# A change to a kernel

A Trainium2 kernel in raw Bass. Each change is traced through the code before it is run; then its result is given, and at the end why.

## The inputs

From the reference program:

~~~python
kernel_name = 'mk_cond_seq_d1_seqx_r2_45b632'
~~~

The reference program's inputs, by name, type and shape:

~~~text
x: float32 [2, 2048, 512]
cond_1024: float32 [2, 512]
L0_cond_Wqkv: float32 [512, 1536]
L0_cond_Wproj: float32 [512, 512]
L0_cond_bproj: float32 [512]
L0_cond_W1: float32 [512, 2048]
L0_cond_b1: float32 [2048]
L0_cond_W2: float32 [2048, 512]
L0_cond_b2: float32 [512]
L0_cond_g1: float32 [512]
L0_cond_be1: float32 [512]
L0_cond_g2: float32 [512]
L0_cond_be2: float32 [512]
L0_cond_Wada: float32 [512, 3072]
L0_cond_bada: float32 [3072]
~~~

## The kernel

This version passes the check below. Parts that the changes do not touch are left out, as marked.

~~~python
from contextlib import ExitStack
import concourse.bass as bass
from concourse import mybir
F32 = mybir.dt.float32
F32R = mybir.dt.float32r
BF16 = mybir.dt.bfloat16
ACT = mybir.ActivationFunctionType
ALU = mybir.AluOpType
AX = mybir.AxisListType
P = 128
BATCH, SEQ, D = 2, 2048, 512
HEADS, HD = 16, 32
HID = 4 * D
TOK = BATCH * SEQ
KT = D // P
HT = HID // P
CH = 512
NCH = TOK // CH
TT = CH // P
GH = P // HD
NG = BATCH * HEADS // GH
# ... lines 22 to 27 left out
V_BADA, V_G1, V_BE1, V_G2, V_BE2, V_B1 = 0, 24, 28, 32, 36, 40
V_ROWS = 56
M_SHA, M_SCA, M_GTA, M_SHM, M_SCM, M_GTM = 0, 4, 8, 12, 16, 20
def raw(ap):
    return ap.bitcast(F32)
def terms(a_hi, a_lo, b_hi, b_lo):
    return ((a_hi, b_hi), (a_lo, b_hi), (a_hi, b_lo))
def await_count(eng, carrier, sem, value):
    eng.wait_ge(sem, value)
    eng.sem_inc(carrier, 1)
class Common:
    def __init__(self, nc, ctx):
        def sb(name, shape, dt=F32):
            return ctx.enter_context(nc.sbuf_tensor(name, shape, dt))
        def dram(name, shape):
            return nc.dram_tensor(name, shape, F32, kind="Internal").ap()
# ... lines 44 to 46 left out
        self.vcol = sb("vcol", [P, V_ROWS])
# ... lines 48 to 50 left out
        self.aff2 = sb("aff2", [P, BATCH, 2, KT])
# ... lines 52 to 55 left out
        self.x2 = dram("x2_scratch", (TOK, D))
        self.xm2 = dram("xm2_scratch", (D, TOK))
        self.gates = dram("gate_scratch", (2 * BATCH * KT, P))
        self.o_stored = [ctx.enter_context(nc.semaphore(f"b_o_stored{u}")) for u in range(2)]
        with ExitStack() as staged:
            self.xn = staged.enter_context(nc.sbuf_tensor("xn", [P, TT, D], F32))
            self.y32 = staged.enter_context(nc.sbuf_tensor("y32", [P, 2, CH], F32))
        self.gate = sb("gate", [P, 2, BATCH, D])
        self.gbias = sb("gbias", [P, BATCH, D])
# ... lines 65 to 67 left out
        def sb(name, shape, dt=F32):
            return ctx.enter_context(nc.sbuf_tensor(name, shape, dt))
        def over(*parts):
            with ExitStack() as staged:
                return [staged.enter_context(nc.sbuf_tensor(name, shape, dt)) for name, shape, dt in parts]
        self.w_raw, self.ada, _, self.st_v, self.xs = over(
            ("w_raw", [P, KT, 3 * D], F32), ("ada", [P, KT, 2 * D], F32), ("rest_of_qx", [P, 4 * CH], F32),
            ("st_v", [P, TT, D], F32), ("xs", [P, 2, TT, D], F32))
        self.mod_raw, self.mod_acc = over(("mod_raw", [P, KT, KT, D], F32), ("mod_acc", [P, KT, BATCH, D], F32))
        at = over(*((f"{n}{b}", [P, KT, D], F32R) for b in range(BATCH) for n in ("p_hi", "p_lo")),
                  ("o_hi0", [P, KT, CH], F32R), ("o_lo0", [P, KT, CH], F32R), ("p_raw", [P, KT, D], F32))
        self.p_hi, self.p_lo, self.o_hi, self.o_lo, self.p_raw = at[0:4:2], at[1:4:2], at[4], at[5], at[6]
        at = over(*((n, [P, KT, D], F32) for n in ("under_p_hi0", "p_full0", "under_p_hi1", "p_full1", "under_o_hi0", "o_in0")))
        self.p_full, self.o_in = at[1:4:2], at[5]
# ... lines 82 to 109 left out
        pos, _ = self.plan.steps[s]
# ... lines 111 to 127 left out
        self.batch = [[(pos, h, t, kc, min(CH, (c * TT + t + 1) * P - kc * CH))
                       for kc in range(c + 1)[::-1] for h in range(GH) for t in range(TT)]
                      for pos, c in enumerate(self.order)]
# ... lines 131 to 142 left out
        span, total, spent, at, passed = sum(weight.values()), sum(price), 0, 0, 0
# ... lines 144 to 160 left out
        first = [i for d, i in self.items_at[1] if not d]
# ... lines 162 to 164 left out
        at = 0
# ... lines 166 to 189 left out
    def norm(self, it):
        return not isinstance(it, int) and it[0] == "norm"
# ... lines 192 to 209 left out
    def through(self, pos, more=True):
# ... lines 211 to 220 left out
def phase_qkv(nc, K, E, L, x, cond, wada, bada, vecs, wqkv):
    with ExitStack() as ctx:
        def sb(name, shape, dt=F32):
            return ctx.enter_context(nc.sbuf_tensor(name, shape, dt))
        def pb(name, shape):
            return ctx.enter_context(nc.psum_tensor(name, shape, F32))
        def sem(name):
            return ctx.enter_context(nc.semaphore(name))
        NT = 3 * D // P
        w_raw, ada, xs, xn, y32, st_v = E.w_raw, E.ada, E.xs, K.xn, K.y32, E.st_v
# ... lines 231 to 235 left out
        xm_hi = sb("xm_hi", [P, 2, KT, CH], F32R)
        xm_lo = sb("xm_lo", [P, 2, KT, CH], F32R)
# ... lines 238 to 251 left out
        tp = [pb(f"tp{i}", [P, CH]) for i in range(2)]
        acc = [pb(f"acc{i}", [P, CH]) for i in range(4)]
# ... lines 254 to 260 left out
        w_loaded = [sem(f"a_w_loaded_{n}") for n in "qkv"]
        w_hi_ready = sem("a_w_hi_ready")
        w_split = [sem(f"a_w_split_{n}") for n in "qkv"]
# ... lines 264 to 266 left out
        x_loaded = [sem(f"a_x_loaded{u}") for u in range(2)]
# ... lines 268 to 271 left out
        tp_ready = sem("a_tp_ready")
        tp_free = sem("a_tp_free")
        xm_ready = sem("a_xm_ready")
        acc_ready = sem("a_acc_ready")
        acc_free = sem("a_acc_free")
# ... lines 277 to 294 left out
        held = sem("a_wait_carrier")
        held_dve = sem("a_dve_wait_carrier")
        block = ctx.enter_context(nc.Block())
# ... lines 298 to 331 left out
            def load_x(n, u):
                sp.dma_start(xs[:, u, :, :], x[n * CH:(n + 1) * CH, :].rearrange("(t p) d -> p t d", p=P)).then_inc(x_loaded[u], 16)
# ... lines 334 to 408 left out
        def _(act):
# ... lines 410 to 422 left out
            def std(n):
                act.wait_ge(var_ready, n + 1)
                nc.scalar.activation(sd[:, :], ve[:, :], ACT.Sqrt).then_inc(sd_ready, 1)
            def body(n, u, more):
# ... lines 427 to 451 left out
        def _(dve):
            links = [0]
            def link(ins):
                links[0] += 1
                ins.then_inc(first_chain, 1)
                dve.wait_ge(first_chain, links[0])
# ... lines 458 to 470 left out
            def statistics(n, u):
                dve.wait_ge(x_loaded[u], (n // 2) * 16 + 16)
                for t in range(TT):
                    ins = nc.vector.bn_stats(bst[:, t, :], xs[:, u, t, :])
                lk(n, 1, ins)
                for t in range(TT):
                    ins = nc.vector.bn_aggr(mv[:, t, :], bst[:, t, :])
                lk(n, 2, ins)
                nc.vector.tensor_scalar(ve[:, :], mv[:, :, 1], EPS, None, ALU.add).then_inc(var_ready, 1)
            def norm(n, u):
                at = [2]
# ... lines 482 to 492 left out
            def modulate(n, u, t):
                b = n // (NCH // BATCH)
                dve.wait_ge(tp_ready, n * KT + t + 1 + 1)
                nc.vector.tensor_scalar(y32[:, t % 2, :], tp[t % 2][:, :], aff(b, 0, t), aff(b, 1, t),
                                        ALU.mult, ALU.add).then_inc(tp_free, 1)
                dve.wait_ge(tp_free, n * KT + t + 1 + 2)
                nc.vector.tensor_copy(xm_hi[:, u, t, :], y32[:, t % 2, :]).then_inc(xm_ready, 1)
                dve.wait_ge(xm_ready, 2 * (n * KT + t) + 1)
                nc.vector.tensor_tensor(xm_lo[:, u, t, :], y32[:, t % 2, :], raw(xm_hi[:, u, t, :]),
                                        ALU.subtract).then_inc(xm_ready, 1)
# ... lines 503 to 529 left out
            def body(n, u, more):
# ... lines 531 to 560 left out
            def item(i):
                it, src = L.opening[i], mx[bank(i)]
# ... lines 563 to 617 left out
        def _(pe):
# ... lines 619 to 635 left out
            def turn(n, t):
                pe.wait_ge(tp_free, n * KT + t + 1)
                if t == 0:
                    pe.wait_ge(xn_ready, TT * (n + 1))
                for s in range(TT):
                    ins = nc.tensor.transpose(tp[t % 2][:, s * P:(s + 1) * P], xn[:, s, t * P:(t + 1) * P], K.ident[:, :])
                ins.then_inc(tp_ready, 1)
            def first_tiles():
                pe.wait_ge(acc_free, KT)
                pe.wait_ge(w_split[0], 1)
                for t in range(KT):
                    pe.wait_ge(xm_ready, 2 * (t + 1))
                    for j in range(KT):
                        cols = slice(j * P, (j + 1) * P)
# ... lines 650 to 655 left out
            def body(n, u, more):
# ... lines 657 to 659 left out
                for j in range(0 if n else KT, NT):
# ... lines 661 to 665 left out
                    for t in range(KT):
                        if j < 2 * KT:
                            cols = slice(j * P, (j + 1) * P)
                            ops = terms(w_hi[:, t, cols], w_lo[:, t, cols], xm_hi[:, u, t, :], xm_lo[:, u, t, :])
                        else:
                            cols = slice((j - 2 * KT) * P, (j - 2 * KT + 1) * P)
# ... lines 672 to 685 left out
            def modulation(m, part_of, b):
                if m == part_of == b == 0:
                    pe.wait_ge(mod_summed, KT * KT * BATCH)
                at = 2 * ((m * KT + part_of) * BATCH + b)
# ... lines 690 to 717 left out
def phase_attention(nc, K, E, L, wproj, bproj):
    ROWS, MROWS = 3 * HD, 3 * HD + 2
    BUF = 5
# ... lines 721 to 723 left out
    with ExitStack() as ctx:
        def sb(name, shape, dt=F32):
            return ctx.enter_context(nc.sbuf_tensor(name, shape, dt))
        def pb(name, shape):
            return ctx.enter_context(nc.psum_tensor(name, shape, F32))
        def sem(name):
            return ctx.enter_context(nc.semaphore(name))
# ... lines 731 to 767 left out
        o_stored = K.o_stored
# ... lines 769 to 774 left out
        gbias_ready = sem("b_gbias_ready")
# ... lines 776 to 778 left out
        held = sem("b_wait_carrier")
        held_dve = sem("b_dve_wait_carrier")
        held_pool = sem("b_pool_wait_carrier")
        block = ctx.enter_context(nc.Block())
# ... lines 783 to 796 left out
        def ready_count(g, n, more=True):
# ... lines 798 to 807 left out
        def _(sp):
            def place(g):
                return g // (HEADS // GH), g % (HEADS // GH)
            def load_k(g, u, kc):
                b, gg = place(g)
                cols = slice(kc * CH, (kc + 1) * CH)
# ... lines 814 to 860 left out
            def body(g, u, after, more):
# ... lines 862 to 911 left out
        def _(pool):
# ... lines 913 to 921 left out
            def add(g, s, more):
# ... lines 923 to 929 left out
                if L.sums[more].first_add(s):
                    pool.wait_ge(r_ready, r_count(g, 1 if pos == 2 else -1))
                    src = prob[:, (s - 1) % BUF, :, m:]
                else:
                    pool.wait_ge(pool_added, add_count(g, n))
                    src = dst
                nc.gpsimd.tensor_tensor(dst, src, prob[:, s % BUF, :, m:], ALU.add).then_inc(pool_added, 1)
            def body(g, u, after, more):
                for s in range(L.NS):
                    if s in L.selects:
                        select(g, s)
                    if s - 1 in L.sums[more].adds:
                        add(g, s - 1, more)
                if not more:
                    for t in range(KT):
                        pool.wait_ge(o_hi_ready, t + 1)
                        nc.gpsimd.tensor_tensor(E.o_lo[:, t, :], E.o_in[:, t, :], raw(E.o_hi[:, t, :]), ALU.subtract).then_inc(o_lo_ready, 1)
            per_group(nc.gpsimd, body)
        @block.scalar
        def _(act):
# ... lines 950 to 974 left out
            def body(g, u, after, more):
# ... lines 976 to 992 left out
        def _(dve):
# ... lines 994 to 997 left out
            def item(g, pre, ready, it, bank, spare):
# ... lines 999 to 1002 left out
                if kc == L.order[pos]:
                    await_count(dve, held_dve, mx_ready, ready + 1)
                    nc.vector.tensor_tensor_reduce(spare[:, 0:w], bank[:, 0:w], K.mask_row[:, CH - w:], 1.0, LOWEST,
                                                   ALU.add, ALU.max, most).then_inc(mx_free, 1)
# ... lines 1007 to 1009 left out
                if it is L.batch[pos][-1]:
# ... lines 1011 to 1013 left out
            def turn(g, ready, pos, bank):
                n = QC * g + pos
                dve.wait_ge(mx_ready, ready + 1)
                dve.wait_ge(m_stored, 32 * n + 32)
                m = bank[0:E.MROW, 0:P]
                nc.vector.tensor_scalar(m_hi[:, pos % 2, :], m, -1.0, None, ALU.mult).then_inc(m_ready, 1)
                dve.wait_ge(m_ready, 2 * n + 1)
                nc.vector.scalar_tensor_tensor(out=m_lo[:, pos % 2, :], in0=m, scalar=-1.0, in1=raw(m_hi[:, pos % 2, :]),
                                               op0=ALU.mult, op1=ALU.subtract).then_inc(m_ready, 1)
                dve.wait_ge(m_ready, 2 * n + 2)
                dve.sem_inc(mx_free, 1)
# ... lines 1025 to 1027 left out
            def normalise(g, pos, bank):
# ... lines 1029 to 1032 left out
                nc.vector.transpose(bank[:, :].rearrange("p (b i) -> p b i", i=SQ),
                                    r_inv[:, :, :].broadcast_to([P, CH // SQ, SQ])).then_inc(r_spread, 1)
# ... lines 1035 to 1037 left out
                nc.vector.tensor_tensor(o_sb[:, pos % 2, :], o_raw[:, pos % 2, :], bank[:, :], ALU.mult).then_inc(o_done, 1)
                dve.wait_ge(o_done, n + 1 + 2)
            def slot(g, d, i, pos_group, more):
                it, pre, bank = L.queue(more)[i], item_count(g + d, i), mx[i % RING]
                if not L.norm(it):
# ... lines 1043 to 1046 left out
                dve.sem_inc(mx_free, 1)
            def body(g, u, after, more):
# ... lines 1049 to 1061 left out
            def gate_weights():
                dve.wait_ge(gates_loaded, 16 * (1 + BATCH))
                dve.wait_ge(p_loaded, 16)
                for b in range(BATCH):
                    for t in range(KT):
                        ins = nc.vector.tensor_tensor(E.p_full[b][:, t, :], E.p_raw[:, t, :], K.gate[:, 0, b, :], ALU.mult)
                    ins.then_inc(p_ready, 1)
                nc.vector.tensor_tensor(K.gbias[:, :, :], K.gbias[:, :, :], K.gate[:, 0, :, :], ALU.mult).then_inc(gbias_ready, 1)
            def weights_low(b):
                dve.wait_ge(p_hi_ready, 2 * b + 2)
                nc.vector.tensor_tensor(E.p_lo[b][:, :, :], E.p_full[b][:, :, :], raw(E.p_hi[b][:, :, :]), ALU.subtract).then_inc(p_split, 1)
            dve.sem_inc(o_sb_free, 2)
            per_group(nc.vector, body)
        @block.tensor
        def _(pe):
            pe.sem_inc(st_ready, 1)
            pe.sem_inc(pv_done, BUF)
            def item(g, u, it, out, free):
# ... lines 1080 to 1085 left out
                if it is L.batch[pos][0]:
# ... lines 1087 to 1091 left out
            def stream_items(g, u, b, more, at):
                found = L.stream(b, more)
                for rank, (d, i) in enumerate(found):
                    it = L.queue(more)[i]
                    if L.slot(rank, len(found)) in at and not L.norm(it):
# ... lines 1097 to 1109 left out
            def product(g, u, s, more):
# ... lines 1111 to 1120 left out
                for h in range(GH):
                    rows = slice(h * HD, (h + 1) * HD)
# ... lines 1123 to 1134 left out
            def total(g, s, pos, more):
                if not L.sums[more].added(pos):
                    pe.wait_ge(pv_done, pv_count(g, s + 1))
                    pe.sem_inc(r_ready, 1)
# ... lines 1139 to 1145 left out
            def body(g, u, after, more):
# ... lines 1147 to 1158 left out
                        product(g, u, s, more)
            scores(0, 0, 0)
            pe.sem_inc(mx_ready, L.readied[True][L.early])
# ... lines 1162 to 1186 stand in the diff
        sd = sb("p_sd", [P, TT])
        rstd = sb("p_rstd", [P, TT])
# ... lines 1189 to 1194 stand in the diff
        hi_ready = sem("p_hi_ready")
        lo_ready = sem("p_lo_ready")
        xb_ready = sem("p_x_with_bias_ready")
        acc_ready = sem("p_acc_ready")
        x2_ready = sem("p_x2_ready")
        x2_stored = [sem(f"p_x2_stored{u}") for u in range(2)]
        var_ready = sem("p_var_ready")
        sd_ready = sem("p_sd_ready")
        xn_ready = sem("p_xn_ready")
# ... lines 1204 to 1212 stand in the diff
                b = batch(n)
                if b:
                    for u in range(2):
                        sp.wait_ge(K.o_stored[u], 16 * 2 * NG)
                cols = slice((n % (NCH // BATCH)) * CH, (n % (NCH // BATCH) + 1) * CH)
                sp.dma_start(o_in[n % OB][:, :, :], K.o[b * KT:(b + 1) * KT, :, cols].rearrange("g p n -> p g n")).then_inc(o_loaded[n % OB], 16)
            def load_x(n):
                sp.dma_start(xs[:, n % 2, :, :], x[n * CH:(n + 1) * CH, :].rearrange("(t p) d -> p t d", p=P)).then_inc(x_loaded[n % 2], 16)
# ... lines 1221 to 1230 stand in the diff
                    sp.wait_ge(acc_ready, TT * (n + 1))
                    load_o(n + OB)
                if n + 2 < NCH:
# ... lines 1234 to 1247 stand in the diff
                for t in range(KT):
                    pool.wait_ge(hi_ready, KT * (n - 1) + t + 1)
                    nc.gpsimd.tensor_tensor(o_lo[n % OB][:, t, :], o_in[n % OB][:, t, :], raw(o_hi[n % OB][:, t, :]),
                                            ALU.subtract).then_inc(lo_ready, 1)
            def with_bias(n):
                pool.wait_ge(x_loaded[n % 2], 16 * (n // 2) + 16)
                for t in range(TT):
                    nc.gpsimd.tensor_tensor(xs[:, n % 2, t, :], K.gbias[:, batch(n), :], xs[:, n % 2, t, :], ALU.add).then_inc(xb_ready, 1)
            with_bias(0)
            low(1)
            with_bias(1)
            low(2)
            for n in range(NCH):
                if n + OB < NCH:
                    low(n + OB)
                if n + 2 < NCH:
                    with_bias(n + 2)
        @block.scalar
        def _(act):
            def high(n):
                act.wait_ge(o_loaded[n % OB], 16 * (n // OB) + (16 if n % OB else 0))
                for t in range(KT):
                    nc.scalar.activation(o_hi[n % OB][:, t, :], o_in[n % OB][:, t, :], ACT.Copy).then_inc(hi_ready, 1)
# ... lines 1271 to 1284 stand in the diff
            def link(ins):
                links[0] += 1
                ins.then_inc(chain, 1)
                dve.wait_ge(chain, links[0])
            def residual(n):
                for t in range(TT):
# ... lines 1291 to 1297 stand in the diff
                link(ins)
                for t in range(TT):
# ... lines 1300 to 1328 stand in the diff
                    pe.wait_ge(lo_ready, KT * n)
                cols = slice(s * P, (s + 1) * P)
                b = batch(n)
                for t in range(KT):
                    for k, (a, c) in enumerate(terms(o_hi[n % OB][:, t, cols], o_lo[n % OB][:, t, cols], E.p_hi[b][:, t, :], E.p_lo[b][:, t, :])):
                        ins = nc.tensor.matmul(acc[s][:, :], a, c, start=(t == 0 and k == 0), stop=(t == KT - 1 and k == 2))
                ins.then_inc(acc_ready, 1)
            def turn(n, t):
                pe.wait_ge(y_ready, n * KT + t + 1)
                if t == 0:
                    pe.wait_ge(xn_ready, TT * (n + 1))
# ... lines 1340 to 1575 stand in the diff
    x = x.rearrange("b t d -> (b t) d")
    out = out.rearrange("b t d -> (b t) d")
    vecs = [(V_BADA, bada), (V_G1, g1), (V_BE1, be1), (V_G2, g2), (V_BE2, be2), (V_B1, b1)]
    with ExitStack() as ctx:
        K = Common(nc, ctx)
        with ExitStack() as early:
            E, L = Early(nc, early), Plan()
            phase_qkv(nc, K, E, L, x, cond, wada, bada, vecs, wqkv)
# ... lines 1584 to 1592 stand in the diff
_OUTS = [((2, 2048, 512), 'float32')]
def kernel(**inputs):
    import numpy as _np
# ... lines 1596 to 1600 left out
    for name in _INS:
        a = _np.ascontiguousarray(inputs[name])
        arrays[f"in_{name}_dram"] = a
        args.append(nc.dram_tensor(f"in_{name}_dram", a.shape, _mybir.dt.from_np(a.dtype), kind="ExternalInput").ap())
    for i, (shape, dtype) in enumerate(_OUTS):
        dt = _mybir.dt.from_np(_np.dtype(dtype))
        args.append(nc.dram_tensor(f"out_{i}_dram", shape, dt, kind="ExternalOutput").ap())
# ... lines 1608 to 1610 left out
~~~

## The check

Each version is built for the chip and then run in the instruction-level simulator with its race detector on. The run must end, and the outputs must be finite and agree with the reference within bounds. A version can fail by a data race, a semaphore race, a deadlock, NaN or inf, wrong values, a read of memory that it has not written, or a refusal by the build. The simulator fills memory that was never written with NaN and refuses most reads of bytes that still belong to an earlier tile.

## Change 1, to the kernel above

~~~diff
--- before.py
+++ after.py
@@ -1162,25 +1162,42 @@
             pe.sem_inc(r_ready, 2)
             scores(0, 0, 1)
             per_group(nc.tensor, body)
-def phase_project(nc, K, E, x):
+def phase_project_mlp(nc, K, E, x, w1, w2, b2, out):
     with ExitStack() as ctx:
         def sb(name, shape, dt=F32):
             return ctx.enter_context(nc.sbuf_tensor(name, shape, dt))
+        def over(*parts):
+            with ExitStack() as staged:
+                return [staged.enter_context(nc.sbuf_tensor(name, shape, dt)) for name, shape, dt in parts]
         def pb(name, shape):
             return ctx.enter_context(nc.psum_tensor(name, shape, F32))
         def sem(name):
             return ctx.enter_context(nc.semaphore(name))
         OB = 3
-        sb("kept", [P, 6, KT, D])
-        o_in, o_hi, o_lo = [E.o_in], [E.o_hi], [E.o_lo]
-        for u in range(1, OB):
-            o_hi.append(sb(f"o_hi{u}", [P, KT, CH], F32R))
-            with ExitStack() as staged:
-                o_in.append(staged.enter_context(nc.sbuf_tensor(f"o_in{u}", [P, KT, CH], F32)))
-            o_lo.append(sb(f"o_lo{u}", [P, KT, CH], F32R))
-        xs = sb("p_xs", [P, 2, TT, D])
-        xn = sb("p_xn", [P, TT, D])
-        y = sb("p_y", [P, 2, KT, CH])
+        PIECE = CH
+        NP = HID // PIECE
+        LAG = 2
+        HB = 2
+        TILE = [P, KT, CH]
+        at = over(("kept", [P, 6, KT, D], F32), *((f"{n}{u}", TILE, F32R) for u in (1, 2) for n in ("o_hi", "o_lo")),
+                  ("p_xs", [P, 2, TT, D], F32), ("p_xn", [P, TT, D], F32), ("p_y", [P, 2, KT, CH], F32))
+        o_hi, o_lo, (xs, xn, y) = [E.o_hi, *at[1:5:2]], [E.o_lo, *at[2:5:2]], at[5:]
+        at = over(("under_o1", [P, 7, KT, D], F32), ("o_in1", TILE, F32), ("under_o2", TILE, F32), ("o_in2", TILE, F32))
+        o_in = [E.o_in, at[1], at[3]]
+        g_hi, g_lo, w1_hi3, w1_lo3, xr, w2_hi3, *at = over(
+            ("m_g_hi", TILE, F32R), ("m_g_lo", TILE, F32R), ("w1_hi3", TILE, F32R), ("w1_lo3", TILE, F32R), ("m_xr", TILE, F32),
+            ("w2_hi3", TILE, F32R), *((f"{n}{k}", TILE, F32R) for k in (1, 2) for n in ("w1_hi", "w1_lo", "w2_hi", "w2_lo")),
+            ("w2_lo3", TILE, F32R))
+        sb("shared", [P, 15, KT, CH])
+        first = [sb(f"{n}0", TILE, F32R) for n in ("w1_hi", "w1_lo", "w2_hi", "w2_lo")]
+        w1_hi, w1_lo = [first[0], at[0], at[4], w1_hi3], [first[1], at[1], at[5], w1_lo3]
+        w2_hi, w2_lo = [first[2], at[2], at[6], w2_hi3], [first[3], at[3], at[7], at[8]]
+        gbias = sb("m_gbias", [P, BATCH, D])
+        xm_hi = sb("m_xm_hi", TILE, F32R)
+        xm_lo = sb("m_xm_lo", TILE, F32R)
+        ms = sb("m_xs", [P, TT, D])
+        g32 = sb("m_g32", [P, 2, CH])
+        gated = sb("m_gated", [P, 1, D])
         bst = sb("p_bst", [P, TT, 6])
         mv = sb("p_mv", [P, TT, 2])
         ve = sb("p_ve", [P, TT])
@@ -1189,6 +1206,7 @@
         tmp = sb("p_tmp", [P, TT])
         tp = [pb(f"p_tp{i}", [P, CH]) for i in range(2)]
         acc = [pb(f"p_acc{i}", [P, D]) for i in range(TT)]
+        hid = [pb(f"m_hid{i}", [P, CH]) for i in range(HB)]
         chain = sem("p_dve_chain")
         o_loaded = [sem(f"p_o_loaded{u}") for u in range(OB)]
         x_loaded = [sem(f"p_x_loaded{u}") for u in range(2)]
@@ -1204,9 +1222,35 @@
         tp_ready = sem("p_tp_ready")
         y_ready = sem("p_y_ready")
         y_stored = [sem(f"p_y_stored{u}") for u in range(2)]
+        b_loaded = sem("m_b_loaded")
+        w_loaded = [sem(f"m_w_loaded{u}") for u in range(2)]
+        w_hi_ready = sem("m_w_hi_ready")
+        w_split = sem("m_w_split")
+        xb2_ready = sem("m_x_ready")
+        xm_loaded = sem("m_xm_loaded")
+        xm_hi_ready = sem("m_xm_hi_ready")
+        xm_split = sem("m_xm_split")
+        m_loaded = sem("m_x_loaded")
+        hid_ready = sem("m_hid_ready")
+        hid_free = sem("m_hid_free")
+        g_hi_ready = sem("m_g_hi_ready")
+        g_ready = sem("m_g_ready")
+        used = sem("m_used")
+        sum_ready = sem("m_acc_ready")
+        sum_free = sem("m_acc_free")
+        out_ready = sem("m_out_ready")
+        out_stored = sem("m_out_stored")
+        held = sem("m_wait_carrier")
         block = ctx.enter_context(nc.Block())
         def batch(n):
             return n // (NCH // BATCH)
+        def y_stores(n):
+            return n // 2 + 1 - (n % 2 == 0)
+        def staged(i):
+            return ms[:, i % 2 * 2:i % 2 * 2 + 2, :]
+        def piece(i, w1_part, w2_part):
+            half = slice(i % 2 * 2, i % 2 * 2 + 2)
+            return (w1_part if i % 4 < 2 else w2_part)[i // 4][:, half, :]
         @block.sync
         def _(sp):
             def load_o(n):
@@ -1221,10 +1265,23 @@
             def store_x2(n):
                 sp.wait_ge(x2_ready, TT * (n + 1))
                 sp.dma_start(K.x2[n * CH:(n + 1) * CH, :].rearrange("(t p) d -> p t d", p=P), xs[:, n % 2, :, :]).then_inc(x2_stored[n % 2], 16)
+            def load_piece(i):
+                if i >= 2:
+                    sp.wait_ge(w_split, i - 1)
+                k, half = i // 4, i % 2 * 2 * P
+                src = w1[half:half + 2 * P, k * PIECE:(k + 1) * PIECE] if i % 4 < 2 else \
+                    w2[k * CH + half:k * CH + half + 2 * P, :]
+                sp.dma_start(staged(i), src.rearrange("(t p) n -> p t n", p=P)).then_inc(w_loaded[i % 2], 16)
+            def load_xm(n):
+                sp.dma_start(xr[:, :, :], K.xm2[:, bass.ds(n * CH, CH)].rearrange("(t p) n -> p t n", p=P)).then_inc(xm_loaded, 16)
+            def load_x2(n):
+                sp.dma_start(ms[:, :, :], K.x2[bass.ds(n * CH, CH), :].rearrange("(t p) d -> p t d", p=P)).then_inc(m_loaded, 16)
             load_x(0)
             load_o(1)
             load_x(1)
             load_o(2)
+            for b in range(BATCH):
+                sp.dma_start(gbias[:, b, :], b2.rearrange("(a n) -> a n", a=1).broadcast_to([P, D])).then_inc(b_loaded, 16)
             store_x2(0)
             for n in range(NCH):
                 if n + OB < NCH:
@@ -1234,14 +1291,35 @@
                     sp.wait_ge(xn_ready, TT * (n + 1))
                     sp.wait_ge(x2_stored[n % 2], 16 * (n // 2) + 16)
                     load_x(n + 2)
+                if n < 6:
+                    load_piece(n)
                 if n + 1 < NCH:
                     store_x2(n + 1)
-                sp.wait_ge(y_ready, KT * (n + 1) + 2)
-                sp.dma_start(K.xm2[:, n * CH:(n + 1) * CH].rearrange("(t p) n -> p t n", p=P), y[:, n % 2, :, :]).then_inc(y_stored[n % 2], 16)
+                if n == NCH - 1:
+                    load_piece(6)
+                    load_piece(7)
+                if n:
+                    sp.wait_ge(y_ready, KT * (n + 1) + 2)
+                    sp.dma_start(K.xm2[:, n * CH:(n + 1) * CH].rearrange("(t p) n -> p t n", p=P), y[:, n % 2, :, :]).then_inc(y_stored[n % 2], 16)
+            for i in range(8, 4 * NP):
+                load_piece(i)
             for u in range(2):
                 sp.wait_ge(x2_stored[u], 16 * NCH // 2)
-                sp.wait_ge(y_stored[u], 16 * NCH // 2)
-                sp.wait_ge(K.o_stored[u], 16 * 2 * NG)
+                sp.wait_ge(y_stored[u], 16 * (NCH // 2 - 1 + u))
+            sp.wait_ge(w_split, 4 * NP)
+            load_x2(0)
+            def body(n, more):
+                if more:
+                    await_count(sp, held, xm_split, KT * (n + 1))
+                    load_xm(n + 1)
+                await_count(sp, held, out_ready, TT * (n + 1))
+                sp.dma_start(out[bass.ds(n * CH, CH), :].rearrange("(t p) d -> p t d", p=P), ms[:, :, :]).then_inc(out_stored, 16)
+                await_count(sp, held, out_stored, 16 * (n + 1))
+                if more:
+                    load_x2(n + 1)
+            with nc.sync.Fori(0, NCH - 1) as n:
+                body(n, True)
+            body(NCH - 1, False)
         @block.gpsimd
         def _(pool):
             def low(n):
@@ -1271,14 +1349,65 @@
             def std(n):
                 act.wait_ge(var_ready, n + 1)
                 nc.scalar.activation(sd[:, :], ve[:, :], ACT.Sqrt).then_inc(sd_ready, 1)
+            def modulate(n, t):
+                if t == 0 and n == 2:
+                    act.wait_ge(xm_split, KT)
+                if t == 0 and n >= 3:
+                    act.wait_ge(y_stored[n % 2], 16 * y_stores(n - 2))
+                act.wait_ge(tp_ready, n * KT + t + 1)
+                nc.scalar.activation(y[:, n % 2, t, :], tp[t % 2][:, :], ACT.Identity, scale=K.aff2[:, batch(n), 0, t:t + 1],
+                                     bias=K.aff2[:, batch(n), 1, t:t + 1]).then_inc(y_ready, 1)
+            def weight_high(i):
+                act.wait_ge(w_loaded[i % 2], 16 * (i // 2 + 1))
+                nc.scalar.activation(piece(i, w1_hi, w2_hi), staged(i), ACT.Copy).then_inc(w_hi_ready, 1)
+            def tile(n, j):
+                act.wait_ge(hid_ready, HT * n + j + 1)
+                act.wait_ge(g_ready, HT * n + j + 1)
+                nc.scalar.activation(g32[:, j % 2, :], hid[j % HB][:, :], ACT.Gelu,
+                                     bias=K.vcol[:, V_B1 + j:V_B1 + j + 1]).then_inc(hid_free, 1)
+                act.wait_ge(hid_free, HT * n + j + 1 + HB)
+                act.wait_ge(used, HT * n + j + 1)
+                nc.scalar.activation(g_hi[:, j % 4, :], g32[:, j % 2, :], ACT.Copy).then_inc(g_hi_ready, 1)
+            def xm_high(n, src):
+                for t in range(KT):
+                    nc.scalar.activation(xm_hi[:, t, :], src[:, t, :], ACT.Copy).then_inc(xm_hi_ready, 1)
             high(1)
             high(2)
             std(0)
-            for n in range(NCH):
+            for n in range(NCH - 2):
+                for t in range(KT):
+                    modulate(n, t)
+                if n == 0:
+                    act.wait_ge(y_ready, KT + 2)
+                    xm_high(0, y[:, 0, :, :])
                 if n + OB < NCH:
                     high(n + OB)
-                if n + 1 < NCH:
-                    std(n + 1)
+                if n < 4:
+                    weight_high(n)
+                std(n + 1)
+            act.wait_ge(acc_ready, TT * NCH)
+            for j in range(HT):
+                if j == KT:
+                    for u in range(2):
+                        act.wait_ge(x2_stored[u], 16 * NCH // 2)
+                        act.wait_ge(y_stored[u], 16 * (NCH // 2 - 1 + u))
+                if j // KT < NP - 1:
+                    weight_high(j + 4)
+                tile(0, j)
+                if j == 0:
+                    std(NCH - 1)
+                if j < 4:
+                    for t in range(j % 2 * 2, j % 2 * 2 + 2):
+                        modulate(NCH - 2 + j // 2, t)
+            act.wait_ge(xm_loaded, 16)
+            xm_high(1, xr)
+            with nc.scalar.Fori(1, NCH - 1) as n:
+                for j in range(HT):
+                    tile(n, j)
+                act.wait_ge(xm_loaded, 16 * (n + 1))
+                xm_high(n + 1, xr)
+            for j in range(HT):
+                tile(NCH - 1, j)
         @block.vector
         def _(dve):
             links = [0]
@@ -1291,7 +1420,7 @@
                     dve.wait_ge(xb_ready, TT * n + t + 1)
                     dve.wait_ge(acc_ready, TT * n + t + 1)
                     nc.vector.tensor_tensor(xs[:, n % 2, t, :], acc[t][:, :], xs[:, n % 2, t, :], ALU.add).then_inc(x2_ready, 1)
-            def norm(n):
+            def statistics(n):
                 for t in range(TT):
                     dve.wait_ge(x2_ready, TT * n + t + 1)
                     ins = nc.vector.bn_stats(bst[:, t, :], xs[:, n % 2, t, :])
@@ -1300,29 +1429,76 @@
                     ins = nc.vector.bn_aggr(mv[:, t, :], bst[:, t, :])
                 link(ins)
                 nc.vector.tensor_scalar(ve[:, :], mv[:, :, 1], EPS, None, ALU.add).then_inc(var_ready, 1)
+            def norm(n):
                 dve.wait_ge(sd_ready, n + 1)
                 newton_rstd(nc, dve, link, ve[:, :], sd[:, :], rstd[:, :], tmp[:, :])
+                if n:
+                    dve.wait_ge(tp_ready, KT * n)
                 for t in range(TT):
                     nc.vector.tensor_scalar(xn[:, t, :], xs[:, n % 2, t, :], mv[:, t, 0:1], rstd[:, t:t + 1],
                                             ALU.subtract, ALU.mult).then_inc(xn_ready, 1)
-            def modulate(n):
-                if n >= 2:
-                    dve.wait_ge(y_stored[n % 2], 16 * (n // 2))
+            def weight_low(i):
+                dve.wait_ge(w_hi_ready, i + 1)
+                nc.vector.tensor_tensor(piece(i, w1_lo, w2_lo), staged(i), raw(piece(i, w1_hi, w2_hi)), ALU.subtract).then_inc(w_split, 1)
+            def tile(n, j):
+                dve.wait_ge(g_hi_ready, HT * n + j + 1)
+                nc.vector.tensor_tensor(g_lo[:, j % 4, :], g32[:, j % 2, :], raw(g_hi[:, j % 4, :]),
+                                        ALU.subtract).then_inc(g_ready, 1)
+            def xm_low(n, src):
                 for t in range(KT):
-                    dve.wait_ge(tp_ready, n * KT + t + 1)
-                    nc.vector.tensor_scalar(y[:, n % 2, t, :], tp[t % 2][:, :], K.aff2[:, batch(n), 0, t:t + 1],
-                                            K.aff2[:, batch(n), 1, t:t + 1], ALU.mult, ALU.add).then_inc(y_ready, 1)
+                    dve.wait_ge(xm_hi_ready, KT * n + t + 1)
+                    nc.vector.tensor_tensor(xm_lo[:, t, :], src[:, t, :], raw(xm_hi[:, t, :]), ALU.subtract).then_inc(xm_split, 1)
+            def finish(n, gate, gated_bias):
+                dve.wait_ge(m_loaded, 16 * (n + 1))
+                for s in range(TT):
+                    nc.vector.tensor_tensor(ms[:, s, :], gated_bias, ms[:, s, :], ALU.add).then_inc(xb2_ready, 1)
+                dve.wait_ge(xb2_ready, TT * (n + 1))
+                for s in range(TT):
+                    dve.wait_ge(sum_ready, TT * n + s + 1)
+                    nc.vector.tensor_tensor(gated[:, 0, :], acc[s][:, :], gate, ALU.mult).then_inc(sum_free, 1)
+                    dve.wait_ge(sum_free, TT * n + s + 1 + TT)
+                    nc.vector.tensor_tensor(ms[:, s, :], gated[:, 0, :], ms[:, s, :], ALU.add).then_inc(out_ready, 1)
+                    dve.wait_ge(out_ready, TT * n + s + 1)
             dve.sem_inc(y_ready, 2)
+            dve.sem_inc(hid_free, HB)
+            dve.sem_inc(g_ready, 2)
             residual(0)
+            statistics(0)
             norm(0)
-            for n in range(NCH):
-                if n + 1 < NCH:
-                    residual(n + 1)
-                modulate(n)
-                if n + 1 < NCH:
-                    norm(n + 1)
+            dve.wait_ge(b_loaded, 16 * BATCH)
+            link(nc.vector.tensor_tensor(gbias[:, :, :], gbias[:, :, :], K.gate[:, 1, :, :], ALU.mult))
+            for n in range(NCH - 2):
+                residual(n + 1)
+                statistics(n + 1)
+                if n == 0:
+                    xm_low(0, y[:, 0, :, :])
+                norm(n + 1)
+                if n < 4:
+                    weight_low(n)
+            residual(NCH - 1)
+            statistics(NCH - 1)
+            dve.wait_ge(x2_ready, TT * NCH)
+            dve.sem_inc(sum_free, TT)
+            for j in range(HT):
+                if j == 1:
+                    norm(NCH - 1)
+                if j // KT < NP - 1:
+                    weight_low(j + 4)
+                tile(0, j)
+            xm_low(1, xr)
+            finish(0, K.gate[:, 1, 0, :], gbias[:, 0, :])
+            with nc.vector.Fori(1, NCH - 1) as n:
+                for j in range(HT):
+                    tile(n, j)
+                xm_low(n + 1, xr)
+                b = n // (NCH // BATCH)
+                finish(n, K.gate[:, 1, bass.ds(b, 1), :], gbias[:, bass.ds(b, 1), :])
+            for j in range(HT):
+                tile(NCH - 1, j)
+            finish(NCH - 1, K.gate[:, 1, BATCH - 1, :], gbias[:, BATCH - 1, :])
         @block.tensor
         def _(pe):
+            pe.sem_inc(used, 4)
             def project(n, s):
                 if n:
                     pe.wait_ge(x2_ready, TT * (n - 1) + s + 1)
@@ -1340,236 +1516,57 @@
                 for s in range(TT):
                     ins = nc.tensor.transpose(tp[t % 2][:, s * P:(s + 1) * P], xn[:, s, t * P:(t + 1) * P], K.ident[:, :])
                 ins.then_inc(tp_ready, 1)
-            for n in range(2):
-                for s in range(TT):
-                    project(n, s)
-            for n in range(NCH):
-                for s in range(TT):
-                    for t in range(2 * s, min(2 * s + 2, KT)):
-                        turn(n, t)
-                    if n + 2 < NCH:
-                        project(n + 2, s)
-def phase_mlp(nc, K, w1, w2, b2, out):
-    with ExitStack() as ctx:
-        def sb(name, shape, dt=F32):
-            return ctx.enter_context(nc.sbuf_tensor(name, shape, dt))
-        def pb(name, shape):
-            return ctx.enter_context(nc.psum_tensor(name, shape, F32))
-        def sem(name):
-            return ctx.enter_context(nc.semaphore(name))
-        PIECE = CH
-        NP = HID // PIECE
-        LAG = 2
-        w1_hi = sb("w1_hi", [P, NP, KT, PIECE], F32R)
-        w1_lo = sb("w1_lo", [P, NP, KT, PIECE], F32R)
-        w2_hi = sb("w2_hi", [P, NP, KT, D], F32R)
-        w2_lo = sb("w2_lo", [P, NP, KT, D], F32R)
-        bias = sb("m_bias", [1, D])
-        bias_hi = sb("m_bias_hi", [1, D], F32R)
-        bias_lo = sb("m_bias_lo", [1, D], F32R)
-        one_row = sb("m_one_row", [1, P], F32R)
-        gbias = sb("m_gbias", [P, BATCH, D])
-        xr = sb("m_xr", [P, KT, CH])
-        xm_hi = sb("m_xm_hi", [P, KT, CH], F32R)
-        xm_lo = sb("m_xm_lo", [P, KT, CH], F32R)
-        xs = sb("m_xs", [P, TT, D])
-        g32 = sb("m_g32", [P, 2, CH])
-        g_hi = sb("m_g_hi", [P, 4, CH], F32R)
-        g_lo = sb("m_g_lo", [P, 4, CH], F32R)
-        gated = sb("m_gated", [P, 1, D])
-        hid = [pb(f"m_hid{i}", [P, CH]) for i in range(4)]
-        acc = [pb(f"m_acc{i}", [P, D]) for i in range(TT)]
-        b_loaded = sem("m_b_loaded")
-        w_loaded = [sem(f"m_w_loaded{u}") for u in range(2)]
-        w_hi_ready = sem("m_w_hi_ready")
-        w_split = sem("m_w_split")
-        bias_ready = sem("m_bias_ready")
-        rows_ready = sem("m_bias_rows_ready")
-        gbias_ready = sem("m_gbias_ready")
-        x_ready = sem("m_x_ready")
-        xm_loaded = sem("m_xm_loaded")
-        xm_hi_ready = sem("m_xm_hi_ready")
-        xm_split = sem("m_xm_split")
-        x_loaded = sem("m_x_loaded")
-        hid_ready = sem("m_hid_ready")
-        hid_free = sem("m_hid_free")
-        g_hi_ready = sem("m_g_hi_ready")
-        g_ready = sem("m_g_ready")
-        used = sem("m_used")
-        acc_ready = sem("m_acc_ready")
-        acc_free = sem("m_acc_free")
-        out_ready = sem("m_out_ready")
-        out_stored = sem("m_out_stored")
-        held = sem("m_wait_carrier")
-        block = ctx.enter_context(nc.Block())
-        def staged(i):
-            return xs[:, i % 2 * 2:i % 2 * 2 + 2, :]
-        def piece(i, w1_part, w2_part):
-            half = slice(i % 2 * 2, i % 2 * 2 + 2)
-            return (w1_part if i % 4 < 2 else w2_part)[:, i // 4, half, :]
-        @block.sync
-        def _(sp):
-            def load_piece(i):
-                k, half = i // 4, i % 2 * 2 * P
-                src = w1[half:half + 2 * P, k * PIECE:(k + 1) * PIECE] if i % 4 < 2 else \
-                    w2[k * CH + half:k * CH + half + 2 * P, :]
-                sp.dma_start(staged(i), src.rearrange("(t p) n -> p t n", p=P)).then_inc(w_loaded[i % 2], 16)
-            def load_xm(n):
-                sp.dma_start(xr[:, :, :], K.xm2[:, bass.ds(n * CH, CH)].rearrange("(t p) n -> p t n", p=P)).then_inc(xm_loaded, 16)
-            def load_x(n):
-                sp.dma_start(xs[:, :, :], K.x2[bass.ds(n * CH, CH), :].rearrange("(t p) d -> p t d", p=P)).then_inc(x_loaded, 16)
-            sp.dma_start(bias[:, :], b2.rearrange("(a n) -> a n", a=1)).then_inc(b_loaded, 16)
-            load_piece(0)
-            load_piece(1)
-            load_xm(0)
-            for i in range(2, 4 * NP):
-                await_count(sp, held, w_split, i - 1)
-                load_piece(i)
-            await_count(sp, held, w_split, 4 * NP)
-            load_x(0)
-            def body(n, more):
-                if more:
-                    await_count(sp, held, xm_split, KT * (n + 1))
-                    load_xm(n + 1)
-                await_count(sp, held, out_ready, TT * (n + 1))
-                sp.dma_start(out[bass.ds(n * CH, CH), :].rearrange("(t p) d -> p t d", p=P), xs[:, :, :]).then_inc(out_stored, 16)
-                await_count(sp, held, out_stored, 16 * (n + 1))
-                if more:
-                    load_x(n + 1)
-            with nc.sync.Fori(0, NCH - 1) as n:
-                body(n, True)
-            body(NCH - 1, False)
-        @block.gpsimd
-        def _(pool):
-            pass
-        @block.scalar
-        def _(act):
-            def high(i):
-                act.wait_ge(w_loaded[i % 2], 16 * (i // 2 + 1))
-                nc.scalar.activation(piece(i, w1_hi, w2_hi), staged(i), ACT.Copy).then_inc(w_hi_ready, 1)
-            def tile(n, j):
-                act.wait_ge(hid_ready, HT * n + j + 1)
-                act.wait_ge(g_ready, HT * n + j + 1)
-                nc.scalar.activation(g32[:, j % 2, :], hid[j % 4][:, :], ACT.Gelu,
-                                     bias=K.vcol[:, V_B1 + j:V_B1 + j + 1]).then_inc(hid_free, 1)
-                act.wait_ge(hid_free, HT * n + j + 1 + 4)
-                act.wait_ge(used, HT * n + j + 1)
-                nc.scalar.activation(g_hi[:, j % 4, :], g32[:, j % 2, :], ACT.Copy).then_inc(g_hi_ready, 1)
-            def xm_high(n):
-                act.wait_ge(xm_loaded, 16 * (n + 1))
+            def hidden(n, j):
+                if j % KT == 0:
+                    pe.wait_ge(w_split, 4 * (j // KT) + 2)
+                pe.wait_ge(hid_free, HT * n + j + 1)
+                cols = slice((j % KT) * P, (j % KT + 1) * P)
                 for t in range(KT):
-                    nc.scalar.activation(xm_hi[:, t, :], xr[:, t, :], ACT.Copy).then_inc(xm_hi_ready, 1)
-            act.wait_ge(b_loaded, 16)
-            nc.scalar.activation(bias_hi[:, :], bias[:, :], ACT.Copy).then_inc(bias_ready, 1)
-            for i in range(2):
-                high(i)
-            xm_high(0)
-            for i in range(2, 4):
-                high(i)
-            for j in range(HT):
-                if j // KT < NP - 1:
-                    high(j + 4)
-                tile(0, j)
-            xm_high(1)
-            with nc.scalar.Fori(1, NCH - 1) as n:
-                for j in range(HT):
-                    tile(n, j)
-                xm_high(n + 1)
-            for j in range(HT):
-                tile(NCH - 1, j)
-        @block.vector
-        def _(dve):
-            def low(i):
-                dve.wait_ge(w_hi_ready, i + 1)
-                nc.vector.tensor_tensor(piece(i, w1_lo, w2_lo), staged(i), raw(piece(i, w1_hi, w2_hi)), ALU.subtract).then_inc(w_split, 1)
-            def tile(n, j):
-                dve.wait_ge(g_hi_ready, HT * n + j + 1)
-                nc.vector.tensor_tensor(g_lo[:, j % 4, :], g32[:, j % 2, :], raw(g_hi[:, j % 4, :]),
-                                        ALU.subtract).then_inc(g_ready, 1)
-            def xm_low(n):
-                for t in range(KT):
-                    dve.wait_ge(xm_hi_ready, KT * n + t + 1)
-                    nc.vector.tensor_tensor(xm_lo[:, t, :], xr[:, t, :], raw(xm_hi[:, t, :]), ALU.subtract).then_inc(xm_split, 1)
-            def finish(n, gate, gated_bias):
-                dve.wait_ge(x_loaded, 16 * (n + 1))
-                for s in range(TT):
-                    nc.vector.tensor_tensor(xs[:, s, :], gated_bias, xs[:, s, :], ALU.add).then_inc(x_ready, 1)
-                dve.wait_ge(x_ready, TT * (n + 1))
-                for s in range(TT):
-                    dve.wait_ge(acc_ready, TT * n + s + 1)
-                    nc.vector.tensor_tensor(gated[:, 0, :], acc[s][:, :], gate, ALU.mult).then_inc(acc_free, 1)
-                    dve.wait_ge(acc_free, TT * n + s + 1 + TT)
-                    nc.vector.tensor_tensor(xs[:, s, :], gated[:, 0, :], xs[:, s, :], ALU.add).then_inc(out_ready, 1)
-                    dve.wait_ge(out_ready, TT * n + s + 1)
-            nc.vector.memset(raw(one_row[:, :]), 1.0).then_inc(bias_ready, 1)
-            dve.wait_ge(bias_ready, 2)
-            nc.vector.tensor_tensor(bias_lo[:, :], bias[:, :], raw(bias_hi[:, :]), ALU.subtract).then_inc(bias_ready, 1)
-            for i in range(2):
-                low(i)
-            xm_low(0)
-            for i in range(2, 4):
-                low(i)
-            dve.sem_inc(hid_free, 4)
-            dve.sem_inc(g_ready, 2)
-            dve.wait_ge(rows_ready, 1)
-            for b in range(BATCH):
-                nc.vector.tensor_tensor(gbias[:, b, :], acc[0][:, :], K.gate[:, 1, b, :], ALU.mult).then_inc(gbias_ready, 1)
-            dve.wait_ge(gbias_ready, BATCH)
-            dve.sem_inc(acc_free, TT)
-            for j in range(HT):
-                if j // KT < NP - 1:
-                    low(j + 4)
-                tile(0, j)
-            xm_low(1)
-            finish(0, K.gate[:, 1, 0, :], gbias[:, 0, :])
-            with nc.vector.Fori(1, NCH - 1) as n:
-                for j in range(HT):
-                    tile(n, j)
-                xm_low(n + 1)
-                b = n // (NCH // BATCH)
-                finish(n, K.gate[:, 1, bass.ds(b, 1), :], gbias[:, bass.ds(b, 1), :])
-            for j in range(HT):
-                tile(NCH - 1, j)
-            finish(NCH - 1, K.gate[:, 1, BATCH - 1, :], gbias[:, BATCH - 1, :])
-        @block.tensor
-        def _(pe):
-            pe.sem_inc(used, 4)
-            pe.wait_ge(bias_ready, 3)
-            nc.tensor.matmul(acc[0][:, :], one_row[:, :], bias_hi[:, :], start=True, stop=False)
-            nc.tensor.matmul(acc[0][:, :], one_row[:, :], bias_lo[:, :], start=False, stop=True).then_inc(rows_ready, 1)
+                    if j == 0:
+                        pe.wait_ge(xm_split, KT * n + t + 1)
+                    for k, (a, b) in enumerate(terms(w1_hi[j // KT][:, t, cols], w1_lo[j // KT][:, t, cols],
+                                                     xm_hi[:, t, :], xm_lo[:, t, :])):
+                        ins = nc.tensor.matmul(hid[j % HB][:, :], a, b, start=(t == 0 and k == 0),
+                                               stop=(t == KT - 1 and k == 2))
+                ins.then_inc(hid_ready, 1)
             def multiply(n, j):
                 if j % KT == 0:
                     pe.wait_ge(w_split, 4 * (j // KT) + 4)
                 pe.wait_ge(g_ready, HT * n + j + 1 + 2)
                 for s in range(TT):
                     if j == 0:
-                        pe.wait_ge(acc_free, TT * n + s + 1)
+                        pe.wait_ge(sum_free, TT * n + s + 1)
                     cols = slice(s * P, (s + 1) * P)
                     for k, (a, b) in enumerate(terms(g_hi[:, j % 4, cols], g_lo[:, j % 4, cols],
-                                                     w2_hi[:, j // KT, j % KT, :], w2_lo[:, j // KT, j % KT, :])):
+                                                     w2_hi[j // KT][:, j % KT, :], w2_lo[j // KT][:, j % KT, :])):
                         ins = nc.tensor.matmul(acc[s][:, :], a, b, start=(j == 0 and k == 0), stop=(j == HT - 1 and k == 2))
                     if j == HT - 1:
-                        ins.then_inc(acc_ready, 1)
+                        ins.then_inc(sum_ready, 1)
                 if j < HT - 1:
                     ins.then_inc(used, 1)
                 else:
-                    pe.wait_ge(acc_ready, TT * (n + 1))
+                    pe.wait_ge(sum_ready, TT * (n + 1))
                     pe.sem_inc(used, 1)
-            with nc.tensor.Fori(0, NCH) as n:
+            for n in range(2):
+                for s in range(TT):
+                    project(n, s)
+            for n in range(NCH - 2):
+                for s in range(TT):
+                    for t in range(2 * s, min(2 * s + 2, KT)):
+                        turn(n, t)
+                    project(n + 2, s)
+            for j in range(HT + LAG):
+                if j < HT:
+                    hidden(0, j)
+                if j >= LAG:
+                    multiply(0, j - LAG)
+                if j < 4:
+                    for t in range(j % 2 * 2, j % 2 * 2 + 2):
+                        turn(NCH - 2 + j // 2, t)
+            with nc.tensor.Fori(1, NCH) as n:
                 for j in range(HT + LAG):
                     if j < HT:
-                        if j % KT == 0:
-                            pe.wait_ge(w_split, 4 * (j // KT) + 2)
-                        pe.wait_ge(hid_free, HT * n + j + 1)
-                        cols = slice((j % KT) * P, (j % KT + 1) * P)
-                        for t in range(KT):
-                            if j == 0:
-                                pe.wait_ge(xm_split, KT * n + t + 1)
-                            for k, (a, b) in enumerate(terms(w1_hi[:, j // KT, t, cols], w1_lo[:, j // KT, t, cols],
-                                                             xm_hi[:, t, :], xm_lo[:, t, :])):
-                                ins = nc.tensor.matmul(hid[j % 4][:, :], a, b, start=(t == 0 and k == 0),
-                                                       stop=(t == KT - 1 and k == 2))
-                        ins.then_inc(hid_ready, 1)
+                        hidden(n, j)
                     if j >= LAG:
                         multiply(n, j - LAG)
 def build(nc, x, cond, wqkv, wproj, bproj, w1, b1, w2, b2, g1, be1, g2, be2, wada, bada, out, phases="abcd"):
@@ -1584,9 +1581,7 @@
             if "b" in phases:
                 phase_attention(nc, K, E, L, wproj, bproj)
         if "c" in phases:
-            phase_project(nc, K, E, x)
-        if "d" in phases:
-            phase_mlp(nc, K, w1, w2, b2, out)
+            phase_project_mlp(nc, K, E, x, w1, w2, b2, out)
 _INS = ['x', 'cond_1024', 'L0_cond_Wqkv', 'L0_cond_Wproj', 'L0_cond_bproj', 'L0_cond_W1', 'L0_cond_b1',
         'L0_cond_W2', 'L0_cond_b2', 'L0_cond_g1', 'L0_cond_be1', 'L0_cond_g2', 'L0_cond_be2',
         'L0_cond_Wada', 'L0_cond_bada']
~~~

### Trace

1. Hunks in order.
 - Signature: `phase_project_mlp` replaces `phase_project` and `phase_mlp`. `over` lays aliases in SBUF, and `shared` reserves 15 tiles.
 - PSUM: `hid` drops from 4 banks to `HB` = 2, beside `tp` (2) and `acc` (4).
 - Semaphores: the `m_*` set joins the `p_*` set. The bias-row semaphores go.
 - SP: b2 is broadcast into `gbias`, weight pieces go through `ms`, xm chunk 0 is not stored, and the end waits change.
 - ACT: takes over `modulate`, plus weight highs and MLP tiles.
 - DVE: `statistics` and `norm` are split, `norm` gains a `tp_ready` wait, and weight lows and `finish` are added.
 - PE: `hidden` is added; the turns for chunks 6 and 7 move into MLP chunk 0.
 - `build`: the "d" call goes.

2. Layout. A TILE is 4·512·4 = 8 KiB. First `over`: kept 0–48, o_hi1 48, o_lo1 56, o_hi2 64, o_lo2 72, xs 80–96, xn 96, y 104–120. Second: o_in1 at 56, o_in2 at 72, on their o_lo as before. Third: g_hi 0, g_lo 8, w1_hi3 16, w1_lo3 24, xr 32, w2_hi3 40, w1_hi1 48, w1_lo1 56, w2_hi1 64, w2_lo1 72, w1_hi2 80, w1_lo2 88, w2_hi2 96, w2_lo2 104, w2_lo3 112. All end at 120 = `shared`. The list indices (`at[0]`, `at[4]`, `at[8]`) pick the matching names.

3. Space. 120 + first 32 + gbias 4 + xm 16 + ms 8 + g32 4 + gated 2 = 186 KiB plus under 0.3 of statistics. The removed MLP phase held 128 + 6.5 + 4 + 8 + 16 + 8 + 4 + 16 + 2 = 192.5 KiB on the same base, so it fits. PSUM is 2 + 4 + 2 = 8 banks exactly.

4. Do early weights overwrite live projection data? Pieces 0–3 go to `first`, outside `shared`. Piece 4 follows `act.wait_ge(acc_ready, TT * NCH)`, so all 32 project groups have ended; DVE's low follows through `w_hi_ready`. g_hi on p_hi0 is written after the same wait. Pieces 8 up, those on xs, xn and y among them, come at j ≥ 4, after ACT waits `x2_stored` 64 each and `y_stored` 48 and 64. Stores on slot 0 are chunks 2, 4, 6 = 48; on slot 1, chunks 1, 3, 5, 7 = 64. xn's last reader, turn(7,3), ended before ACT's modulate(7,3) at j=3. This closes.

5. `y_ready` now has DVE's +2 and ACT's increments. turn(0,0) and turn(0,1) need 1 and 2, which only DVE can supply, since modulate(0,0) needs `tp_ready` 1. turn(0,2) needs 3 = modulate(0,0), the previous reader of tp[0]. `hid_free` (+2) has the same form: ACT's first tile depends on PE having passed its wait; `g_ready` is raised by DVE alone. No ambiguous wait.

6. y slots. modulate(2) waits `xm_split` 4, that is both splits of y slot 0. modulate(3) waits 16·y_stores(1) = 16, modulate(4) 16·y_stores(2) = 16, modulate(6) 32, modulate(7) 48. Each is the full count of stores issued on that slot, so two stores never share the count in flight. The Trainium skill's DMA page warns about that sharing. `w_loaded` is safe likewise: piece i waits `w_split` i−1, which is piece i−2 finished.

7. First trips for deadlock. DVE n=0: residual(1), statistics(1), xm_low(0) needs ACT xm_high(0), which needs `y_ready` 6 and so four turns; PE's project(2,0) between them needs x2_ready 5, already given. norm(1) needs std(1), after high(3) and weight_high(0); SP issues load_o(3) on acc_ready 4 and piece 0 on xn_ready 4, both met. Middle trip, n=3: SP reaches piece 3 after y_ready 14 = modulate(2), with w_split 2 from weight_low(1); ACT's weight_high(3) then std(4) release norm(4). Last, n=5: norm(6) needs std(6) and tp_ready 24; project(7,0) needs x2_ready 25, given by residual(6). No cycle.

8. Overlapped chunk 0. PE j=0: hidden, turn(6,0), turn(6,1) with xn_ready 28. ACT j=0: weight_high(4), tile, std(7) (var_ready 8 was given before DVE's loop), modulate(6,0–1). PE j=1: turn(6,2) needs y_ready 27 = 2 + 25, given. DVE j=1: norm(7) needs tp_ready 28, from turn(6,3), which needs y_ready 28, given. PE j=2: multiply(0,0) needs g_ready 3 from DVE j=0; turn(7,0) needs xn_ready 32 from norm(7). Piece 6 needs w_split 5 (DVE j=0) and SP's earlier y_ready 30 (ACT j=1). Piece 7 needs w_split 6, after norm(7). SP's y_ready 34 comes from ACT j=3, before ACT's j=4 store waits. PE j=4 needs w_split 6, j=6 needs 8, j=8 needs 10 and j=10 needs 12; each comes from DVE three tiles earlier. It advances.

9. `hid` with two banks: hidden(0,2) needs `hid_free` 3 = the Gelu of tile 0 on that bank. Tile j needs `g_ready` j+1, that is DVE tile j−2. No loop. The MLP's first matmul into `acc` waits `sum_free`, raised after `dve.wait_ge(x2_ready, TT * NCH)`, so residual(7) has read it.

10. Does `norm` still protect xn, now that DVE no longer modulates? `dve.wait_ge(tp_ready, KT * n)` covers it. `statistics(n+1)` rewrites mv only after waiting for DVE's own later residual adds. xs slot 1 for chunk 7 stays until w1_lo2 at j=4.

11. Tail. load_x2(0) follows w_split 16, all x2 stores and y stores. In SP's loop n=0 loads xm chunk 1 on xm_split 4; ACT waits xm_loaded 16 for xm_high(1), and 16(n+1) in the loop. n=6 loads chunk 7 on xm_split 28. The xr region (o_hi0) was last read by project(6), ended. Chunk 0 comes from y, so its unwritten xm2 columns are never read.

12. Operands. Identity reads PSUM with [P,1] scale and bias: legal on ScalarE, whose affine is scale·x + bias, as DVE computed. b2 is broadcast over partitions, `b_loaded` 32 is awaited, and gbias is linked after the multiply; gate·(acc + b2) is kept. K.gate row 1 is loaded in earlier phases.

13. Removed final `K.o_stored` wait: load_o(4) still waits for it. Until then, could an attention store still be reading SBUF under `gbias`, `ms` or `first`? The place of o_sb and attention's end waits are in left-out lines, so this cannot be decided; the old phase also wrote new buffers before that wait.

14. Weighing. No printed line shows a fault. The riskiest access is the weight and y aliasing in `shared`, closed by `act.wait_ge(acc_ready, TT * NCH)` and the j == KT store waits. The remaining doubt is step 13, a possible data race. A pass is forecast.

Verdict before the run: it passes the check (chance of passing: 76 in 100).

### Result

The version passed the check.

## Why change 1 passed

A near version deadlocked:

~~~text
DeadlockException: Deadlock detected!
simulate(): machine quiescent with 34 timeline(s) still parked — deadlock:
  core 0 I-15082: parked on SemWait { wait: SyncWait { sync_type: semaphore, id: 215, ant_name: Some("p_y_ready"), wait_mode: sem_ge_imm, wait_value: Some(34), wait_reg: None }, receive_overhead_ns: 0 }
  core 0 I-15393: parked on SemWait { wait: SyncWait { sync_type: semaphore, id: 219, ant_name: Some("m_w_loaded0"), wait_mode: sem_ge_imm, wait_value: Some(64), wait_reg: None }, receive_overhead_ns: 8 }
[cut]
~~~

From that version to this one:

~~~diff
--- before.py
+++ after.py
@@ -1296,8 +1296,11 @@
                 if n + 1 < NCH:
                     store_x2(n + 1)
+                if n == NCH - 1:
+                    load_piece(6)
+                    load_piece(7)
                 if n:
                     sp.wait_ge(y_ready, KT * (n + 1) + 2)
                     sp.dma_start(K.xm2[:, n * CH:(n + 1) * CH].rearrange("(t p) n -> p t n", p=P), y[:, n % 2, :, :]).then_inc(y_stored[n % 2], 16)
-            for i in range(6, 4 * NP):
+            for i in range(8, 4 * NP):
                 load_piece(i)
             for u in range(2):
~~~

It could most easily have broken where SP, ACT and the late modulations meet. ACT runs `weight_high(j + 4)` before `modulate(NCH - 2 + j // 2, t)`, so at j = 2 it needs piece 6, `w_loaded[0]` 16·(6//2+1) = 64, before it can modulate chunk 7. SP's last chunk store waits `y_ready` 4·8+2 = 34: DVE's 2 and all 32 modulations.

The line that keeps this right is `if n == NCH - 1:` with `load_piece(6)` and `load_piece(7)` ahead of that store. Piece 6 needs `w_split` 5, from DVE's j = 0. Piece 7 needs 6, from j = 1 after `norm(NCH - 1)`, whose `tp_ready` 28 needs only modulations of chunk 6. Neither needs chunk 7 modulated.

The near version loaded both after the store, through `for i in range(6, 4 * NP):`. Its message shows `p_y_ready` parked at 34 (I-15082, likely SP) and `m_w_loaded0` at 64 (I-15393, likely ACT): SP waits for modulations that ACT has not reached, and ACT for the piece that SP has not issued. The rule comes from the code and the message: an in-order stream must issue a load before its own wait on work that needs that load.

On a chip. No chip run of this version is shown, and a pass in the simulator leaves that open.

The trace in hindsight. The forecast was right. Step 8 decided it: it has piece 6 need `w_split` 5 and "SP's earlier y_ready 30 (ACT j=1)", piece 7 need `w_split` 6, and `y_ready` 34 come from "ACT j=3", which fits the printed order. It did not spell out that loading after the 34 wait would close a cycle. One sentence of step 2 is false: "All end at 120" does not hold for the second list, which ends at 80 KiB with `o_in2` at 72. That list still lies inside `shared`, so nothing turned on it.

The result settles the doubt of step 13 for the checker: no race was reported. That step rested on left-out lines, as did step 12's "K.gate row 1 is loaded in earlier phases".

To carry over. When a change interleaves two phases on in-order streams, check that a load which another engine needs before producing a count is issued ahead of the loader's own wait on that count, and follow the last trips with real values.
